# A change to a kernel

A Trainium2 kernel in raw Bass. Each change is traced through the code before it is run; then its result is given, and at the end why.

## The inputs

From the reference program:

~~~python
kernel_name = 'mk_seq_postln_d1_jaxref_r4_b56138'
_drawn_inputs = setup_inputs
def setup_inputs(seed: int=0):
    np.random.seed(seed)
    _w = jnp.asarray
    def _L0_attn_setup():
        import jax, jax.numpy as jnp
        import numpy as np
        import math
        D_MODEL = 512
        NUM_HEADS = 16
        HEAD_DIM = D_MODEL // NUM_HEADS
        key = jax.random.key(seed)
        k_x, k_wqkv, k_bqkv, k_wo, k_bo = jax.random.split(key, 5)
        B, S = (2, 512)
        scale = 1.0 / math.sqrt(D_MODEL)
        return {'x': jax.random.normal(k_x, (B, S, D_MODEL), dtype=jnp.float32), 'w_qkv': jax.random.normal(k_wqkv, (3 * D_MODEL, D_MODEL), dtype=jnp.float32) * scale, 'b_qkv': jax.random.normal(k_bqkv, (3 * D_MODEL,), dtype=jnp.float32) * 0.01, 'w_out': jax.random.normal(k_wo, (D_MODEL, D_MODEL), dtype=jnp.float32) * scale, 'b_out': jax.random.normal(k_bo, (D_MODEL,), dtype=jnp.float32) * 0.01}
    _L0_attn_in = _L0_attn_setup()
    def _L0_ffn_setup():
        import jax, jax.numpy as jnp
        import numpy as np
        ZERO_POINT = 128.0
        def _dequant(wq, scale):
            return (wq.astype(jnp.float32) - ZERO_POINT) * scale[:, None]
        key = jax.random.key(seed)
        ks = jax.random.split(key, 7)
        H, I = (512, 2048)
        B, S = (2, 512)
        hidden_state = jax.random.normal(ks[0], (B, S, H), dtype=jnp.float32)
        gate_w = jax.random.randint(ks[1], (I, H), 0, 64, dtype=jnp.int32)
        up_w = jax.random.randint(ks[2], (I, H), 0, 64, dtype=jnp.int32)
        down_w = jax.random.randint(ks[3], (H, I), 0, 64, dtype=jnp.int32)
        gate_scale = jax.random.uniform(ks[4], (I,), dtype=jnp.float32) * 0.02
        up_scale = jax.random.uniform(ks[5], (I,), dtype=jnp.float32) * 0.02
        down_scale = jax.random.uniform(ks[6], (H,), dtype=jnp.float32) * 0.02
        return {'hidden_state': hidden_state, 'gate_w': gate_w, 'gate_scale': gate_scale, 'up_w': up_w, 'up_scale': up_scale, 'down_w': down_w, 'down_scale': down_scale}
    _L0_ffn_in = _L0_ffn_setup()
    _d = {'L0_attn_x': _L0_attn_in['x'], 'L0_attn_w_qkv': _L0_attn_in['w_qkv'], 'L0_attn_b_qkv': _L0_attn_in['b_qkv'], 'L0_attn_w_out': _L0_attn_in['w_out'], 'L0_attn_b_out': _L0_attn_in['b_out'], 'L0_ffn_gate_w': _L0_ffn_in['gate_w'], 'L0_ffn_gate_scale': _L0_ffn_in['gate_scale'], 'L0_ffn_up_w': _L0_ffn_in['up_w'], 'L0_ffn_up_scale': _L0_ffn_in['up_scale'], 'L0_ffn_down_w': _L0_ffn_in['down_w'], 'L0_ffn_down_scale': _L0_ffn_in['down_scale']}
    _x0 = _d['L0_attn_x']
    _d['L0_attn_x'] = jax.random.normal(jax.random.fold_in(jax.random.key(seed), 1), (4, 512, 512), dtype=_x0.dtype)
    del _x0
    return _d
def setup_inputs(seed=0):
    import zlib
    import numpy as np
    out = dict(_drawn_inputs(seed))
    spreads = {}
    factors = {}
    for name, (base, spread) in spreads.items():
        noise = np.random.default_rng([zlib.crc32(name.encode()), seed]).standard_normal(out[name].shape)
        drawn = base * np.exp(spread * noise) if base else spread * noise
        out[name] = jnp.asarray(drawn.astype(out[name].dtype))
    for name, factor in factors.items():
        out[name] = (out[name] * factor).astype(out[name].dtype)
    return out
~~~

## The kernel

This version passes the check below. Parts that the changes do not touch are left out, as marked.

~~~python
import concourse.bass as bass
from concourse import mybir
from contextlib import ExitStack
from itertools import chain
def postln_block_kernel(nc: bass.Bass, x, w_qkv, b_qkv, w_out, b_out, gate_w, gate_scale, up_w, up_scale,
                        down_w, down_scale, out):
    F32, F32R, I32 = mybir.dt.float32, mybir.dt.float32r, mybir.dt.int32
    ALU, ACT = mybir.AluOpType, mybir.ActivationFunctionType
    P = 128
    B, S, D = x.shape
    HD = 32
    H = D // HD
    I = gate_w.shape[0]
    ND = D // P
    NT = S // P
    NI = I // P
    HG = P // HD
    NG = H // HG
    NE = 3 * D
# ... lines 20 to 22 left out
    STEPS = NT * HG
    X_STEPS = [8, 10, 12, 14]
    AHEAD = 2
# ... lines 26 to 31 stand in the diff
    STACK = 3 * HD
    STACK_DMAS = 6 * 16
    FRONT = ([("x", c) for c in range(ND)] + [("q", 0), ("k", 0)] + [("v", t) for t in range(NT)] +
             [("q", 1), ("k", 1)])
    def filling(first, ahead, g):
        jobs = [("q", g + 2), ("k", g + 2)] if ahead or g + 2 < NG else []
        if g == 0 and not first:
# ... lines 39 to 55 left out
        jobs = []
# ... lines 57 to 64 left out
    class Jobs:
# ... lines 66 to 68 left out
        def bank(self, *job):
            return self.place[job] % 2
        def done(self, *job):
            return self.batches * (PER_BATCH // 2) + self.place[job] // 2 + 1
# ... lines 73 to 75 left out
    def jobs_of(b, first, ahead):
        if first:
            return Jobs(0, batch_jobs(True, ahead), len(FRONT))
        return Jobs(b - 1, batch_jobs(False, ahead), len(FRONT) + IN_FIRST)
    def jobs_before(b):
        return Jobs(b - 1, batch_jobs(False, True), len(FRONT) + IN_FIRST - PER_BATCH)
    y1_dram = nc.dram_tensor("y1_scratch", (B * S, D), F32, kind="Internal").ap()
# ... lines 83 to 88 stand in the diff
    FIRST_PIECES = [("g", 0), ("u", 0)] + [("d", 0, t) for t in range(ND)]
    def pieces_at(i):
        r, t = i // TPR + 1, i % TPR
        return ([("g", i + 1), ("u", i + 1)] if i + 1 < NI else []) + [("d", r, t) if r < NI // TPR else ("y", t)]
    PIECES = FIRST_PIECES + [p for i in range(NI) for p in pieces_at(i)]
    WEIGHTS = [p for p in PIECES if p[0] != "y"]
    INTS = 10
    HIDS = NT
# ... lines 97 to 102 stand in the diff
    with ctx:
        def sb(name, shape, dt=F32, where=ctx):
            return where.enter_context(nc.sbuf_tensor(name, shape, dt))
        def sem(name):
            return ctx.enter_context(nc.semaphore(name))
        def sem_pair(name):
            return [sem(f"{name}{i}") for i in range(2)]
        ident = sb("ident", [P, P])
        x_tok = sb("x_tok", [P, NT, D])
# ... lines 112 to 117 stand in the diff
        ln_rstd = sb("ln_rstd", [P, NT])
        half_power = sb("half_power", [P, NT])
        att = ExitStack()
        q_stack = [sb(f"q_stack{i}", [STACK, HG, S], F32R, att) for i in range(2)]
        k_stack = [sb(f"k_stack{i}", [STACK, HG, S], F32R, att) for i in range(2)]
        wT_hi = sb("wT_hi", [P, ND, NE + D], F32R, att)
        wT_lo = sb("wT_lo", [P, ND, NE + D], F32R, att)
# ... lines 125 to 127 left out
        k_lo = sb("k_lo", [P, S], F32R, att)
        v_tok = sb("v_tok", [P, NT, D], F32, att)
        v_next = sb("v_next", [P, NT, D], F32, att)
        attT_hi = sb("attT_hi", [P, NG, S], F32R, att)
        attT_lo = sb("attT_lo", [P, NG, S], F32R, att)
        causal = sb("causal", [P, S], F32, att)
        row_max = sb("row_max", [P, NT, HG], F32, att)
# ... lines 135 to 143 stand in the diff
        P_WIDTH = [(qb + 1) * P for qb in range(NT)]
        P_FIRST = [HG * sum(P_WIDTH[:qb]) for qb in range(NT)]
        probs_sb = sb("probs_sb", [P, HG * sum(P_WIDTH)], F32, att)
        probs = [probs_sb[:, P_FIRST[qb]:P_FIRST[qb] + HG * P_WIDTH[qb]].rearrange("p (j k) -> p j k", j=HG)
                 for qb in range(NT)]
        probsT = sb("probsT", [P, 2, HG, P], F32, att)
        w_stage = [t.rearrange("p (s d) -> p s d", s=TPR) for t in
# ... lines 151 to 153 left out
        ffn = ExitStack()
        w_int = sb("w_int", [P, INTS, D], I32, ffn)
        w_shift = sb("w_shift", [P, SHIFTS, D], F32, ffn)
# ... lines 157 to 159 left out
        d_scaled = sb("d_scaled", [P, NT, D], F32, ffn)
        gateT = sb("gateT", [P, ND, I], F32R, ffn)
        upT = sb("upT", [P, ND, I], F32R, ffn)
        downT = sb("downT", [P, NI, D], F32R, ffn)
        yT_next = sb("yT_next", [P, ND, S], F32, ffn)
        silu = sb("silu", [P, 2, S], F32, ffn)
        hid = sb("hid", [P, 2, S], F32, ffn)
# ... lines 167 to 172 stand in the diff
        gate_acc, up_acc, down_acc = bank[0:4:2], bank[1:4:2], bank[4:8]
        piece_bank = [gate_acc[1], up_acc[1]]
        consts_ready = sem("consts_ready")
        pool_step = sem("pool_step")
        bias_loaded = sem("bias_loaded")
        w_first = [sem(f"w_first{s}") for s in range(TPR)]
# ... lines 179 to 185 left out
        pj_full = sem_pair("pj_full")
        pj_drained = sem_pair("pj_drained")
# ... lines 188 to 204 left out
        stat_done = sem("stat_done")
        mv_done = sem("mv_done")
        var_done = sem("var_done")
# ... lines 208 to 213 stand in the diff
        piece_full = sem("piece_full")
        fw_placed = sem("fw_placed")
        yT_kept = sem("yT_kept")
        y_loaded = sem("y_loaded")
        r_loaded = sem("r_loaded")
        yT_full = sem("yT_full")
        yT_hi_done = sem("yT_hi_done")
        yT_done = sem("yT_done")
        gate_full = sem("gate_full")
        up_full = sem("up_full")
        silu_done = sem("silu_done")
        hid_done = sem("hid_done")
        hid_hi_done = sem("hid_hi_done")
        hid_ready = sem("hid_ready")
        down_full = sem("down_full")
        d_done = sem("d_done")
# ... lines 230 to 236 left out
        def wait_alone(eng, sem, value):
            value = eng.to_reg(value) if not isinstance(value, int) else value
            eng.wait_ge(consts_ready, 1)
# ... lines 240 to 246 stand in the diff
            if kind == "u":
                return upT[:, :, n * P:(n + 1) * P]
            if kind == "d":
                return downT[:, TPR * n:TPR * (n + 1), piece[2] * P:(piece[2] + 1) * P]
            return yT_next[:, n, :].rearrange("p (t q) -> p t q", t=NT)
        def piece_evicted(piece):
            if piece[0] == "y":
                return yT_kept, piece[1] + 1
            return fw_placed, WEIGHTS.index(piece) + 1
        def evict_block(eng, parity, b, n, copy):
# ... lines 257 to 262 stand in the diff
        def by_row(wT, first):
            return wT[:, :, bass.ds(first, P)].rearrange("p c (d j) -> p c j d", j=HG)
        block = ctx.enter_context(nc.Block())
        @block.sync
        def _(sp):
            def load_w(r):
                src = w_qkv[r * TPR * P:(r + 1) * TPR * P, :] if r < NE // (TPR * P) else w_out
                sp.dma_start(w_stage[r], src.rearrange("(s p) d -> p s d", p=P)).then_inc(w_loaded[r], 16)
            for s in range(TPR):
                sp.dma_start(w_stage[0][:, s, :], w_qkv[s * P:(s + 1) * P, :]).then_inc(w_first[s], 16)
            load_w(1)
            sp.dma_start(x_tok[:, :, :], x_v[0]).then_inc(x_loaded, 16)
            with nc.allow_non_contiguous_dma(reason="a bias per partition"):
                for j in range(HG):
                    sp.dma_start(bias_qk[j:P:HG, :],
                                 b_qkv[0:2 * D].rearrange("(c j d) -> j d c", j=HG, d=HD)[j]).then_inc(bias_loaded, 16)
            sp.dma_start(bias_v[:, :], b_qkv[2 * D:3 * D].partition_broadcast(P)).then_inc(bias_loaded, 16)
            sp.dma_start(bias_o[:, :], b_out.partition_broadcast(P)).then_inc(bias_loaded, 16)
            for r in range(2, NROUND):
                load_w(r)
            sp.wait_ge(w_full, NROUND * TPR)
            sp.dma_start(z_tok[:, :, :], x_v[0]).then_inc(z_loaded, 16)
            def stack(jobs, b, r):
                wait_alone(sp, pj_drained[jobs.bank("k", r)], jobs.done("k", r))
                if r >= 2:
                    wait_alone(sp, score_full, b * (UNITS * HG) + (r - 1) * (NT * HG))
                for n, (qs, ks) in enumerate(((q_hi, k_hi), (q_hi, k_lo), (q_lo, k_hi))):
                    to = slice(HD * n, HD * (n + 1))
                    sp.dma_start(q_stack[r % 2][to, :, :].bitcast(F32), qs[:, :].bitcast(F32)).then_inc(stacked, 16)
                    sp.dma_start(k_stack[r % 2][to, :, :].bitcast(F32), ks[:, :].bitcast(F32)).then_inc(stacked, 16)
            stack(front_jobs, 0, 0)
            stack(front_jobs, 0, 1)
            def store_y1(b):
# ... lines 296 to 303 stand in the diff
                    sp.wait_ge(y1_stored, 16 * NT)
                    sp.dma_start(x_tok[:, :, :], y1_v[0]).then_inc(x_loaded, 16)
                for g in range(NG):
                    if ("k", g + 2) in jobs.place:
                        stack(jobs, b, g + 2)
                    if g == 0 and not first:
                        store_y1(b - 1)
# ... lines 311 to 316 stand in the diff
            batch(B - 1, False, False)
            def load_piece(m):
                kind, n = WEIGHTS[m][:2]
                if m >= INTS:
                    sp.wait_ge(fw_shifted, m - INTS + 1)
                src = gate_v[n] if kind == "g" else up_v[n] if kind == "u" else down_v[n, WEIGHTS[m][2]]
                sp.dma_start(w_int[:, m % INTS, :], src).then_inc(fw_loaded[m % INTS], 16)
            sp.wait_ge(score_full, B * UNITS * HG)
            for m in range(INTS):
                load_piece(m)
            with nc.allow_non_contiguous_dma(reason="a scale per partition"):
# ... lines 328 to 336 stand in the diff
            store_y1(B - 1)
            sp.wait_ge(y1_stored, 16 * B * NT)
            sp.dma_start(z_tok[:, :, :], y1_v[0]).then_inc(r_loaded, 16)
            def store_out(b):
                for t in range(NT):
                    wait_alone(sp, out_done, b * NT + t + 1)
                    sp.dma_start(of_batch(out_v, b)[:, t, :], z_tok[:, t, :]).then_inc(out_stored, 16)
            def ffn_batch(b, ahead):
                if ahead:
                    wait_alone(sp, yT_kept, b * ND)
                    sp.dma_start(x_tok[:, :, :], of_batch(y1_v, b + 1)).then_inc(y_loaded, 16)
                store_out(b - 1)
                wait_alone(sp, out_stored, b * (16 * NT))
                sp.dma_start(z_tok[:, :, :], of_batch(y1_v, b)).then_inc(r_loaded, 16)
# ... lines 351 to 356 left out
        def _(pool):
# ... lines 358 to 377 left out
                nc.gpsimd.tensor_tensor(attT_lo[:, g, :], attT[:, :], attT_hi[:, g, :].bitcast(F32),
                                        ALU.subtract).then_inc(att_ready, 1)
            def batch(b, first):
# ... lines 381 to 387 stand in the diff
                    if u == NORM_AT and not first:
                        apply_norm(b - 1)
                    if u == UNITS - NT:
                        pool.wait_ge(z_loaded, b * 16 + 16)
                        for t in range(NT):
                            last = nc.gpsimd.tensor_tensor(z_tok[:, t, :], z_tok[:, t, :], bias_o[:, :], ALU.add)
                        last.then_inc(res_ready, 1)
                att_lo(b, NG - 1)
# ... lines 396 to 401 stand in the diff
            for t in range(NT):
                pool.wait_ge(var2_done, B + t)
# ... lines 404 to 406 left out
        def _(act):
            act.wait_ge(consts_ready, 1)
            nc.scalar.activation(ln_rstd[:, :], half_power[:, :], ACT.Exp).then_inc(pT_evicted[0], 1)
            with act.Fori(0, NROUND // 2) as r:
                for s in range(TPR):
                    act.wait_ge(w_full, r * TPR + s + 1)
# ... lines 413 to 486 left out
                att_hi(jobs, b, NG - 1)
            batch(0, True, True)
# ... lines 489 to 497 stand in the diff
                nc.scalar.activation(silu[:, i % 2, :], bank[:, :], ACT.Silu,
                                     scale=g_scale[:, i:i + 1]).then_inc(silu_done, 1)
            def hidden_hi(b, i):
                act.wait_ge(hid_done, b * NI + i + 1)
                nc.scalar.activation(hid_hi[:, i % HIDS, :], hid[:, i % 2, :], ACT.Copy).then_inc(hid_hi_done, 1)
            def y_hi(b):
                act.wait_ge(up_full, (b + 1) * NI)
# ... lines 505 to 521 stand in the diff
                for n, i in enumerate(turns):
                    if isinstance(i, tuple):
                        for c in (i[1], i[1] + 1):
                            act.wait_ge(yT_full, (b - 1) * ND + c + 1)
                            nc.scalar.activation(yT_next[:, c, :], (gate_acc, up_acc)[c % 2][n % 2][:, :],
                                                 ACT.Copy).then_inc(yT_kept, 1)
                    else:
                        gate_out(b, i, gate_acc[n % 2])
                        hidden_hi(b, i)
                if ahead:
                    y_hi(b)
            with act.Fori(1, B - 1) as b:
                ffn_batch(b, True)
            ffn_batch(B - 1, False)
# ... lines 536 to 541 stand in the diff
                    first = r * (TPR * P) + s * P
                    dve.wait_ge(w_hi_done, r * TPR + s + 1)
                    nc.vector.tensor_tensor(by_row(wT_lo, first),
                                            w_bank[s][:, :].rearrange("p (c j d) -> p c j d", c=ND, j=HG),
                                            by_row(wT_hi, first).bitcast(F32), ALU.subtract).then_inc(w_free, 1)
            dve.wait_ge(bias_loaded, 16 * (HG + 2))
            dve.wait_ge(consts_ready, 1)
            def x_lo(jobs, count, c):
                dve.wait_ge(x_hi_done, count + c + 1)
                nc.vector.tensor_tensor(xT_lo[:, c, :], pj[jobs.bank("x", c)][:, :], xT_hi[:, c, :].bitcast(F32),
                                        ALU.subtract).then_inc(pj_drained[jobs.bank("x", c)], 1)
# ... lines 553 to 612 left out
            def outputs(jobs, kind, b, t):
                dve.wait_ge(pj_full[jobs.bank(kind, t)], jobs.done(kind, t))
                if t == 0:
                    dve.wait_ge(res_ready, b + 1)
                nc.vector.tensor_tensor(z_tok[:, t, :], pj[jobs.bank(kind, t)][:, :], z_tok[:, t, :],
                                        ALU.add).then_inc(pj_drained[jobs.bank(kind, t)], 1)
                dve.wait_ge(pj_drained[jobs.bank(kind, t)], jobs.done(kind, t))
                statistics(b, t, stat_done, mv_done)
            def shift_piece(m):
                dve.wait_ge(fw_loaded[m % INTS], 16 * (m // INTS + 1))
                if m >= SHIFTS:
                    dve.wait_ge(piece_full, PIECES.index(WEIGHTS[m - SHIFTS]) + 1)
                nc.vector.tensor_scalar(w_shift[:, m % SHIFTS, :], w_int[:, m % INTS, :], -ZERO_POINT, None,
                                        ALU.add).then_inc(fw_shifted, 1)
            def take(jobs, b, over):
                for kind, n in over:
                    if kind == "v":
# ... lines 630 to 635 stand in the diff
                    g, qb = divmod(u, NT)
                    for j in range(HG):
# ... lines 638 to 647 left out
                        for kind, n in over.get(u * HG + j, []):
                            if kind in "qk":
# ... lines 650 to 664 stand in the diff
            with dve.Fori(1, B - 1) as b:
                batch(b, False, True)
            batch(B - 1, False, False)
            def hidden(b, i, bank):
                dve.wait_ge(up_full, b * NI + i + 1)
                dve.wait_ge(silu_done, b * NI + i + 1)
                nc.vector.scalar_tensor_tensor(out=hid[:, i % 2, :], in0=bank[:, :], scalar=u_scale[:, i:i + 1],
                                               in1=silu[:, i % 2, :], op0=ALU.mult, op1=ALU.mult).then_inc(hid_done, 1)
                dve.wait_ge(hid_hi_done, b * NI + i + 1)
                nc.vector.tensor_tensor(hid_lo[:, i % HIDS, :], hid[:, i % 2, :], hid_hi[:, i % HIDS, :].bitcast(F32),
                                        ALU.subtract).then_inc(hid_ready, 1)
            def y_lo(b):
                for c in range(ND):
                    dve.wait_ge(yT_hi_done, b * ND + c + 1)
# ... lines 679 to 712 left out
            def ffn_batch(b, ahead):
                steps = finish(b - 1)
                for n, i in enumerate(turns_of(ahead)):
                    if not isinstance(i, tuple):
                        hidden(b, i, up_acc[n % 2])
                        next(steps, None)
                if ahead:
                    y_lo(b)
                    for t in range(NT):
                        drain_down(b, t)
# ... lines 723 to 735 left out
        def _(pe):
            pe.wait_ge(consts_ready, 1)
            def transpose_weights(r):
                for s in range(TPR):
# ... lines 740 to 742 left out
                    for c in range(ND):
                        last = nc.tensor.transpose(w_bank[s][:, c * P:(c + 1) * P], w_stage[r][:, s, c * P:(c + 1) * P],
# ... lines 745 to 750 left out
            def transpose_x(jobs, b, c):
                if c == 0:
                    pe.wait_ge(x_loaded, b * 16 + 16)
                acc = bank_for(jobs, "x", c)
                for t in range(NT):
                    last = nc.tensor.transpose(acc[:, t * P:(t + 1) * P], x_tok[:, t, c * P:(c + 1) * P], ident[:, :])
                last.then_inc(pj_full[jobs.bank("x", c)], 1)
            def project(jobs, x_jobs, r):
                for n, kind in enumerate("qk"):
                    acc = bank_for(jobs, kind, r)
                    e = slice(n * D + r % NG * P, n * D + (r % NG + 1) * P)
                    for c in range(ND):
                        if x_jobs is not None and n == 0:
                            pe.wait_ge(pj_drained[x_jobs.bank("x", c)], x_jobs.done("x", c))
                        first, final = c == 0, c == ND - 1
# ... lines 766 to 769 left out
                        last = nc.tensor.matmul(acc[:, :], wT_lo[:, c, e], xT_hi[:, c, :], start=False, stop=final)
# ... lines 771 to 773 left out
            def project_values(jobs, t):
                acc = bank_for(jobs, "v", t)
                tok = slice(t * P, (t + 1) * P)
                for c in range(ND):
                    for n, (a, w) in enumerate(((xT_hi, wT_hi), (xT_hi, wT_lo), (xT_lo, wT_hi))):
                        last = nc.tensor.matmul(acc[:, :], a[:, c, tok], w[:, c, 2 * D:3 * D], start=c == 0 and n == 0,
# ... lines 780 to 793 left out
            def transpose_block(b, u, kb):
# ... lines 795 to 797 left out
                for j in range(HG):
                    if kb == 0:
                        pe.wait_ge(exp_done, (b * UNITS + u) * HG + j + 1)
                    last = nc.tensor.transpose(pT[n % 2][:, j * P:(j + 1) * P], probs[qb][:, j, kb * P:(kb + 1) * P],
                                               ident[:, :])
                last.then_inc(pT_full, 1)
            def weighted_values(jobs, first, b, u, kb):
                n = block_of(u, kb)
                g, qb = divmod(u, NT)
                if qb == 0 and not (first and g < 2):
                    old, r = (jobs, g - 2) if g >= 2 else (jobs_before(b), g - 2 + NG)
                    pe.wait_ge(pj_drained[old.bank("r", r)], old.done("r", r))
# ... lines 810 to 812 left out
                for j in range(HG):
                    h = g * HG + j
                    last = nc.tensor.matmul(pv_acc[g % 2][j * HD:(j + 1) * HD, qb * P:(qb + 1) * P],
                                            v_tok[:, kb, h * HD:(h + 1) * HD], probsT[:, n % 2, j, :],
                                            start=kb == 0, stop=kb == qb)
                if qb == NT - 1 and kb == qb:
                    last.then_inc(pv_full, 1)
            def transpose_inverse(jobs, b, g):
                acc = bank_for(jobs, "r", g)
# ... lines 822 to 828 stand in the diff
            for c in range(ND):
                transpose_x(front_jobs, 0, c)
            pe.wait_ge(w_free, NROUND // 2 * TPR)
# ... lines 832 to 835 left out
            pe.wait_ge(w_free, NROUND * TPR)
# ... lines 837 to 846 left out
            def project_out(jobs, kind, b, t):
                acc = bank_for(jobs, kind, t)
                tok = slice(t * P, (t + 1) * P)
                for c in range(NG):
                    if t == 0:
                        pe.wait_ge(att_ready, b * NG + c + 1)
                    for n, (a, w) in enumerate(((attT_hi, wT_hi), (attT_hi, wT_lo), (attT_lo, wT_hi))):
                        last = nc.tensor.matmul(acc[:, :], a[:, c, tok], w[:, c, NE:NE + D], start=c == 0 and n == 0,
# ... lines 855 to 858 left out
            def batch(b, first, ahead):
                jobs = jobs_of(b, first, ahead)
                waiting = None
                for u in range(UNITS):
# ... lines 863 to 868 left out
                    for j in range(HG):
# ... lines 870 to 874 left out
                        if waiting:
                            weighted_values(jobs, first, b, *waiting)
# ... lines 877 to 883 left out
                weighted_values(jobs, first, b, *waiting)
# ... lines 885 to 887 left out
                            pass
            batch(0, True, True)
# ... lines 890 to 990 stand in the diff
    import numpy as _np
    import concourse.bacc as _bacc
# ... lines 993 to 1005 left out
~~~

## The check

Each version is built for the chip and then run in the instruction-level simulator with its race detector on. The run must end, and the outputs must be finite and agree with the reference within bounds. A version can fail by a data race, a semaphore race, a deadlock, NaN or inf, wrong values, a read of memory that it has not written, or a refusal by the build. The simulator fills memory that was never written with NaN and refuses most reads of bytes that still belong to an earlier tile.

## Change 1, to the kernel above

~~~diff
--- before.py
+++ after.py
@@ -26,6 +26,7 @@
     SCALE = float(HD) ** -0.5
     EPS = 1e-5
     ZERO_POINT = 128.0
+    EXACT = 4096
     FLOOR = -3.0e38
     TPR = 4
     NROUND = (NE + D) // (P * TPR)
@@ -83,6 +84,9 @@
     x_v = x.rearrange("b (t p) d -> b p t d", p=P)
     y1_v = y1_dram.rearrange("(b t p) d -> b p t d", p=P, t=NT)
     out_v = out.rearrange("b (t p) d -> b p t d", p=P)
+    assert NI // TPR == B
+    scan_v = [w.rearrange("(r t p) c -> r p t c", p=P, t=TPR) for w in (gate_w, up_w)] + [
+        down_w.rearrange("(t p) (r c) -> r p t c", p=P, c=TPR * P)]
     gate_v = gate_w.rearrange("(i p) d -> i p d", p=P)
     up_v = up_w.rearrange("(i p) d -> i p d", p=P)
     down_v = down_w.rearrange("(t p) (r c) -> r t p c", p=P, c=TPR * P)
@@ -97,6 +101,8 @@
     SHIFTS = 4
     TURNS = list(range(9)) + [("y", 0)] + list(range(9, 12)) + [("y", 2)] + list(range(12, NI))
     LAST = B - 1
+    SCAN_UNITS = [10, 13]
+    SCANS = len(scan_v) * TPR
     def of_batch(view, b):
         return view[bass.ds(b, 1)].rearrange("o p t d -> (o p) t d")
     ctx = ExitStack()
@@ -112,6 +118,9 @@
         xT_hi = sb("xT_hi", [P, ND, S], F32R)
         xT_lo = sb("xT_lo", [P, ND, S], F32R)
         z_tok = sb("z_tok", [P, NT, D])
+        scan_rows = sb("scan_rows", [P, 1])
+        scan_top = sb("scan_top", [1, 1])
+        wide_flag = sb("wide_flag", [1, 1], I32)
         ln_stat = sb("ln_stat", [P, NT, 6])
         ln_mv = sb("ln_mv", [P, NT, 2])
         ln_var = sb("ln_var", [P, NT])
@@ -135,9 +144,10 @@
         neg_max = sb("neg_max", [P, NT, HG], F32, att)
         row_sum = sb("row_sum", [P, NT, HG], F32, att)
         inv_sum = sb("inv_sum", [P, 2, NT, HG], F32, att)
-        inv_wide = sb("inv_wide", [P, 2, NT, HG, HD], F32, att)
+        inv_wide = sb("inv_wide", [P, NT + 1, HG, HD], F32, att)
         invT = sb("invT", [P, S], F32, att)
         attT = sb("attT", [P, S], F32, att)
+        scan_or = sb("scan_or", [P, TPR * P], I32, att)
         bias_qk = sb("bias_qk", [P, 2 * NG], F32, att)
         bias_v = sb("bias_v", [P, D], F32, att)
         bias_o = sb("bias_o", [P, D], F32, att)
@@ -167,6 +177,13 @@
         hid_hi = sb("hid_hi", [P, HIDS, S], F32R, ffn)
         hid_lo = sb("hid_lo", [P, HIDS, S], F32R, ffn)
         ffn.close()
+        raw = ExitStack()
+        sb("ahead_of_weights", [P, (INTS + SHIFTS + 1 + NT) * D + 2 * NI], F32, raw)
+        gateT_wide = sb("gateT_wide", [P, ND, I], F32, raw)
+        upT_wide = sb("upT_wide", [P, ND, I], F32, raw)
+        downT_wide = sb("downT_wide", [P, NI, D], F32, raw)
+        raw.close()
+        exact_weights, wide_weights = (gateT, upT, downT), (gateT_wide, upT_wide, downT_wide)
         bank = [ctx.enter_context(nc.psum_tensor(f"bank{i}", [P, 512], F32)) for i in range(8)]
         pj, score, pT, pv_acc = bank[0:2], bank[2:4], bank[4:6], bank[6:8]
         w_bank = bank[2:6]
@@ -208,6 +225,11 @@
         rstd_done = sem("rstd_done")
         y1_done = sem("y1_done")
         y1_stored = sem("y1_stored")
+        scan_loaded = sem("scan_loaded")
+        scanned = sem("scanned")
+        scan_bits = sem("scan_bits")
+        scan_top_done = sem("scan_top_done")
+        scan_done = sem("scan_done")
         scales_loaded = sem("scales_loaded")
         fw_loaded = [sem(f"fw_loaded{i}") for i in range(INTS)]
         fw_shifted = sem("fw_shifted")
@@ -240,7 +262,8 @@
             eng.wait_ge(sem, value)
         def turns_of(ahead):
             return TURNS if ahead else list(range(NI))
-        def piece_place(piece):
+        def piece_place(piece, weights):
+            gateT, upT, downT = weights
             kind, n = piece[:2]
             if kind == "g":
                 return gateT[:, :, n * P:(n + 1) * P]
@@ -257,6 +280,8 @@
             eng.wait_ge(pT_full, b * (NG * BLOCKS) + n + 1)
             copy(probsT[:, n % 2, :, :], pT[parity][:, :].rearrange("p (j q) -> p j q", j=HG)).then_inc(
                 pT_evicted[parity], 1)
+        def wide_place(g, qb):
+            return qb if qb else NT * (g % 2)
         def block_of(u, kb):
             g, qb = divmod(u, NT)
             return g * BLOCKS + qb * (qb + 1) // 2 + kb
@@ -296,8 +321,14 @@
                 for t in range(NT):
                     wait_alone(sp, y1_done, b * NT + t + 1)
                     sp.dma_start(of_batch(y1_v, b)[:, t, :], z_tok[:, t, :]).then_inc(y1_stored, 16)
+            def load_scan(b, k):
+                if k > 0:
+                    wait_alone(sp, scanned, b * SCANS + k * TPR)
+                sp.dma_start(x_tok[:, :, :].bitcast(I32), of_batch(scan_v[k], b)).then_inc(scan_loaded, 16)
             def batch(b, first, ahead):
                 jobs = jobs_of(b, first, ahead)
+                if not first:
+                    wait_alone(sp, scanned, b * SCANS)
                 if ahead:
                     sp.dma_start(x_tok[:, :, :], of_batch(x_v, b + 1)).then_inc(x_loaded, 16)
                 else:
@@ -311,6 +342,11 @@
                     if g == 1 and not first:
                         wait_alone(sp, y1_stored, b * (16 * NT))
                         sp.dma_start(z_tok[:, :, :], of_batch(x_v, b)).then_inc(z_loaded, 16)
+                    if g == 1:
+                        for c in range(ND - 2, ND):
+                            wait_alone(sp, pj_full[jobs.bank("x", c)], jobs.done("x", c))
+                    if g >= 1:
+                        load_scan(b, g - 1)
             batch(0, True, True)
             with sp.Fori(1, B - 1) as b:
                 batch(b, False, True)
@@ -328,9 +364,7 @@
                 sp.dma_start(g_scale[:, :], gate_scale.rearrange("(c p) -> p c", p=P)).then_inc(scales_loaded, 16)
                 sp.dma_start(u_scale[:, :], up_scale.rearrange("(c p) -> p c", p=P)).then_inc(scales_loaded, 16)
             sp.dma_start(d_scale[:, :], down_scale.partition_broadcast(P)).then_inc(scales_loaded, 16)
-            last_jobs = jobs_of(B - 1, False, False)
-            for c in range(ND - 2, ND):
-                sp.wait_ge(pj_full[last_jobs.bank("x", c)], last_jobs.done("x", c))
+            sp.wait_ge(scanned, B * SCANS)
             sp.dma_start(x_tok[:, :, :], y1_v[1]).then_inc(y_loaded, 16)
             for m in range(INTS, len(WEIGHTS)):
                 load_piece(m)
@@ -381,7 +415,7 @@
                 for u in range(UNITS):
                     g, qb = divmod(u, NT)
                     wait_alone(pool, inv_done, b * UNITS + u + 1)
-                    nc.gpsimd.tensor_copy(inv_wide[:, g % 2, qb, :, :],
+                    nc.gpsimd.tensor_copy(inv_wide[:, wide_place(g, qb), :, :],
                                           inv_sum[:, g % 2, qb, :].unsqueeze(2).broadcast_to((P, HG, HD))).then_inc(inv_widened, 1)
                     if g > 0 and qb == 0:
                         att_lo(b, g - 1)
@@ -396,6 +430,10 @@
             batch(0, True)
             with pool.Fori(1, B) as b:
                 batch(b, False)
+            pool.wait_ge(scan_bits, 3)
+            nc.gpsimd.tensor_reduce(scan_top[:, :], scan_rows[:, :], mybir.AxisListType.XYZWC, ALU.max).then_inc(scan_top_done, 1)
+            pool.wait_ge(scan_top_done, 1)
+            nc.gpsimd.tensor_scalar(wide_flag[:, :], scan_top[:, :], 0.0, None, ALU.is_gt).then_inc(scan_done, 1)
             apply_norm(B - 1)
             with pool.Fori(0, B - 1) as b:
                 root(b, var2_done, rstd2_done)
@@ -489,9 +527,10 @@
             with act.Fori(1, B - 1) as b:
                 batch(b, False, True)
             batch(B - 1, False, False)
-            def evict_piece(n):
+            def evict_piece(n, weights):
                 act.wait_ge(piece_full, n + 1)
-                nc.scalar.activation(piece_place(PIECES[n]), piece_bank[n % 2][:, :].rearrange("p (c e) -> p c e", c=TPR),
+                nc.scalar.activation(piece_place(PIECES[n], weights),
+                                     piece_bank[n % 2][:, :].rearrange("p (c e) -> p c e", c=TPR),
                                      ACT.Copy).then_inc(piece_evicted(PIECES[n])[0], 1)
             def gate_out(b, i, bank):
                 act.wait_ge(gate_full, b * NI + i + 1)
@@ -505,17 +544,24 @@
                 for c in range(ND):
                     act.wait_ge(yT_kept, b * ND + c + 1)
                     nc.scalar.activation(xT_hi[:, c, :], yT_next[:, c, :], ACT.Copy).then_inc(yT_hi_done, 1)
-            for n in range(len(FIRST_PIECES)):
-                evict_piece(n)
-            act.wait_ge(scales_loaded, 48)
-            n = len(FIRST_PIECES)
-            for i in range(NI):
-                gate_out(0, i, gate_acc[0])
-                evict_piece(n)
-                hidden_hi(0, i)
-                for m in range(1, len(pieces_at(i))):
-                    evict_piece(n + m)
-                n += len(pieces_at(i))
+            def first_batch(weights):
+                for n in range(len(FIRST_PIECES)):
+                    evict_piece(n, weights)
+                act.wait_ge(scales_loaded, 48)
+                n = len(FIRST_PIECES)
+                for i in range(NI):
+                    gate_out(0, i, gate_acc[0])
+                    evict_piece(n, weights)
+                    hidden_hi(0, i)
+                    for m in range(1, len(pieces_at(i))):
+                        evict_piece(n + m, weights)
+                    n += len(pieces_at(i))
+            act.wait_ge(scan_done, 1)
+            wide = act.value_load(wide_flag[0:1, 0:1], min_val=0, max_val=1)
+            with act.If(wide < 1):
+                first_batch(exact_weights)
+            with act.If(wide > 0):
+                first_batch(wide_weights)
             y_hi(0)
             def ffn_batch(b, ahead):
                 turns = turns_of(ahead)
@@ -536,6 +582,7 @@
         @block.vector
         def _(dve):
             nc.vector.memset(ln_stat[:, :, :], 0.0).then_inc(pT_evicted[1], 1)
+            nc.vector.memset(scan_or[:, :], 0).then_inc(scan_bits, 1)
             nc.vector.memset(ln_mv[:, :, :], 0.0).then_inc(d_done, 1)
             with dve.Fori(0, NROUND // 2) as r:
                 for s in range(TPR):
@@ -630,6 +677,12 @@
                         values(jobs, n)
                     if kind == "o":
                         outputs(jobs, kind, b - 1, n)
+            def scan(b, n):
+                dve.wait_ge(scan_loaded, (b * len(scan_v) + n // TPR + 1) * 16)
+                if n or not (isinstance(b, int) and b == 0):
+                    wait_alone(dve, scanned, b * SCANS + n)
+                nc.vector.tensor_tensor(scan_or[:, :], scan_or[:, :], x_tok[:, n % TPR, :].bitcast(I32),
+                                        ALU.bitwise_or).then_inc(scanned, 1)
             def batch(b, first, ahead):
                 jobs, over = jobs_of(b, first, ahead), filled(first, ahead)
                 for u in range(UNITS):
@@ -650,15 +703,24 @@
                                 qk_lo(jobs, b, kind, n)
                         if g == NG - 3 and s - 1 in X_STEPS:
                             x_lo(jobs, (b + 1) * ND, X_STEPS.index(s - 1))
+                        if u in SCAN_UNITS:
+                            scan(b, SCAN_UNITS.index(u) * TPR + j)
                     if ahead or u + AHEAD < UNITS:
                         negate_max(b, u + AHEAD)
                     if u == NORM_AT - 1 and not first:
                         variance(b - 1, mv_done, var_done)
                 take(jobs, b, over.get(UNITS * HG, []))
                 normalise(jobs, b, NG - 1)
+                for n in range(len(SCAN_UNITS) * TPR, SCANS):
+                    scan(b, n)
                 if not ahead:
                     for m in range(SHIFTS):
                         shift_piece(m)
+                    dve.wait_ge(scanned, B * SCANS)
+                    nc.vector.tensor_scalar(scan_or[:, :], scan_or[:, :], EXACT.bit_length() - 1, None,
+                                            ALU.logical_shift_right).then_inc(scan_bits, 1)
+                    dve.wait_ge(scan_bits, 2)
+                    nc.vector.tensor_reduce(scan_rows[:, :], scan_or[:, :], mybir.AxisListType.X, ALU.max).then_inc(scan_bits, 1)
                     for t in range(NT):
                         outputs(jobs, "f", b, t)
             batch(0, True, True)
@@ -822,7 +884,7 @@
                 pe.wait_ge(inv_widened, b * UNITS + (g + 1) * NT)
                 for qb in range(NT):
                     last = nc.tensor.transpose(acc[:, qb * P:(qb + 1) * P],
-                                               inv_wide[:, g % 2, qb, :, :].rearrange("p j d -> p (j d)"), ident[:, :])
+                                               inv_wide[:, wide_place(g, qb), :, :].rearrange("p j d -> p (j d)"), ident[:, :])
                 last.then_inc(pj_full[jobs.bank("r", g)], 1)
             for r in range(NROUND // 2):
                 transpose_weights(r)
@@ -890,101 +952,108 @@
             with pe.Fori(1, B - 1) as b:
                 batch(b, False, True)
             batch(B - 1, False, False)
-            last_jobs = jobs_of(B - 1, False, False)
-            def transpose_y(b, c, acc):
-                if c == 0:
-                    pe.wait_ge(y_loaded, b * 16)
-                for t in range(NT):
-                    last = nc.tensor.transpose(acc[:, t * P:(t + 1) * P], x_tok[:, t, c * P:(c + 1) * P], ident[:, :])
-                return last
-            def transpose_piece(n):
-                piece = PIECES[n]
-                if n >= 2:
-                    pe.wait_ge(*piece_evicted(PIECES[n - 2]))
-                acc = piece_bank[n % 2]
-                if piece[0] == "y":
-                    transpose_y(1, piece[1], acc).then_inc(piece_full, 1)
-                    return
-                m = WEIGHTS.index(piece)
-                pe.wait_ge(fw_shifted, m + 1)
-                for c in range(TPR):
-                    last = nc.tensor.transpose(acc[:, c * P:(c + 1) * P], w_shift[:, m % SHIFTS, c * P:(c + 1) * P],
-                                               ident[:, :])
-                last.then_inc(piece_full, 1)
-            def gate_up(b, i, n, arrived):
-                cols = slice(i * P, (i + 1) * P)
-                for kind, w, acc, full in (("g", gateT, gate_acc, gate_full), ("u", upT, up_acc, up_full)):
-                    if isinstance(b, int) and b == 0:
-                        pe.wait_ge(*piece_evicted((kind, i)))
-                    for c in range(ND):
-                        if i == 0 and kind == "g":
-                            arrived(c)
-                        nc.tensor.matmul(acc[n][:, :], w[:, c, cols], xT_hi[:, c, :], start=c == 0, stop=False)
-                        last = nc.tensor.matmul(acc[n][:, :], w[:, c, cols], xT_lo[:, c, :], start=False, stop=c == ND - 1)
-                    last.then_inc(full, 1)
-            def down_block(b, i, t):
-                tok = slice(t * P, (t + 1) * P)
-                nc.tensor.matmul(down_acc[t][:, :], hid_hi[:, i % HIDS, tok], downT[:, i, :], start=i == 0, stop=False)
-                return nc.tensor.matmul(down_acc[t][:, :], hid_lo[:, i % HIDS, tok], downT[:, i, :], start=False,
-                                        stop=i == NI - 1)
-            def down(b, i):
-                pe.wait_ge(hid_ready, b * NI + i + 1)
-                if i == 0:
-                    pe.wait_ge(d_done, b * NT + 1)
-                for t in range(NT):
-                    last = down_block(b, i, t)
-                last.then_inc(down_full, 1)
-            for t in range(NT - 2, NT):
-                pe.wait_ge(pj_drained[last_jobs.bank("f", t)], last_jobs.done("f", t))
-            n = 0
-            for piece in FIRST_PIECES:
-                transpose_piece(n)
-                n += 1
-            for i in range(NI):
-                if i >= 1:
-                    pe.wait_ge(hid_done, i)
-                gate_up(0, i, 0, lambda c: pe.wait_ge(pj_drained[last_jobs.bank("x", c)], last_jobs.done("x", c)))
-                for piece in pieces_at(i)[:-1]:
+            def ffn(w_gate, w_up, w_down, form):
+                last_jobs = jobs_of(B - 1, False, False)
+                def transpose_y(b, c, acc):
+                    if c == 0:
+                        pe.wait_ge(y_loaded, b * 16)
+                    for t in range(NT):
+                        last = nc.tensor.transpose(acc[:, t * P:(t + 1) * P], x_tok[:, t, c * P:(c + 1) * P], ident[:, :])
+                    return last
+                def transpose_piece(n):
+                    piece = PIECES[n]
+                    if n >= 2:
+                        pe.wait_ge(*piece_evicted(PIECES[n - 2]))
+                    acc = piece_bank[n % 2]
+                    if piece[0] == "y":
+                        transpose_y(1, piece[1], acc).then_inc(piece_full, 1)
+                        return
+                    m = WEIGHTS.index(piece)
+                    pe.wait_ge(fw_shifted, m + 1)
+                    for c in range(TPR):
+                        last = nc.tensor.transpose(acc[:, c * P:(c + 1) * P], w_shift[:, m % SHIFTS, c * P:(c + 1) * P],
+                                                   ident[:, :])
+                    last.then_inc(piece_full, 1)
+                def gate_up(b, i, n, arrived):
+                    cols = slice(i * P, (i + 1) * P)
+                    for kind, w, acc, full in (("g", w_gate, gate_acc, gate_full), ("u", w_up, up_acc, up_full)):
+                        if isinstance(b, int) and b == 0:
+                            pe.wait_ge(*piece_evicted((kind, i)))
+                        for c in range(ND):
+                            if i == 0 and kind == "g":
+                                arrived(c)
+                            nc.tensor.matmul(acc[n][:, :], w[:, c, cols], form(xT_hi[:, c, :]), start=c == 0, stop=False)
+                            last = nc.tensor.matmul(acc[n][:, :], w[:, c, cols], form(xT_lo[:, c, :]), start=False, stop=c == ND - 1)
+                        last.then_inc(full, 1)
+                def down_block(b, i, t):
+                    tok = slice(t * P, (t + 1) * P)
+                    nc.tensor.matmul(down_acc[t][:, :], form(hid_hi[:, i % HIDS, tok]), w_down[:, i, :], start=i == 0, stop=False)
+                    return nc.tensor.matmul(down_acc[t][:, :], form(hid_lo[:, i % HIDS, tok]), w_down[:, i, :], start=False,
+                                            stop=i == NI - 1)
+                def down(b, i):
+                    pe.wait_ge(hid_ready, b * NI + i + 1)
+                    if i == 0:
+                        pe.wait_ge(d_done, b * NT + 1)
+                    for t in range(NT):
+                        last = down_block(b, i, t)
+                    last.then_inc(down_full, 1)
+                for t in range(NT - 2, NT):
+                    pe.wait_ge(pj_drained[last_jobs.bank("f", t)], last_jobs.done("f", t))
+                n = 0
+                for piece in FIRST_PIECES:
                     transpose_piece(n)
                     n += 1
-                if i >= 1:
-                    if (i - 1) % TPR == 0:
-                        pe.wait_ge(*piece_evicted(("d", (i - 1) // TPR, ND - 1)))
-                    down(0, i - 1)
-                transpose_piece(n)
-                n += 1
-            down(0, NI - 1)
-            pe.wait_ge(yT_kept, ND)
-            def ffn_batch(b, ahead):
-                turns = turns_of(ahead)
-                for n, i in enumerate(turns):
-                    if n >= 2:
-                        before = turns[n - 2]
-                        if isinstance(before, tuple):
-                            pe.wait_ge(yT_kept, b * ND + before[1] + 2)
-                        else:
-                            pe.wait_ge(hid_done, b * NI + before + 1)
-                    if isinstance(i, tuple):
-                        for c in (i[1], i[1] + 1):
-                            transpose_y(b + 1, c, (gate_acc, up_acc)[c % 2][n % 2]).then_inc(yT_full, 1)
-                        continue
-                    gate_up(b, i, n % 2, lambda c: pe.wait_ge(yT_done, (b - 1) * ND + c + 1))
-                    if i >= 1 and (ahead or i - 1 < NI - NT):
-                        down(b, i - 1)
-                if ahead:
-                    down(b, NI - 1)
-            with pe.Fori(1, B - 1) as b:
-                ffn_batch(b, True)
-            ffn_batch(B - 1, False)
-            for t in range(2):
-                for i in range(NI - NT, NI - 1):
-                    pe.wait_ge(hid_ready, LAST * NI + i + 1)
-                    down_block(LAST, i, t)
-            pe.wait_ge(hid_ready, LAST * NI + NI)
-            for t in range(NT):
-                for i in range(NI - 1 if t < 2 else NI - NT, NI):
-                    last = down_block(LAST, i, t)
-                last.then_inc(down_full, 1)
+                for i in range(NI):
+                    if i >= 1:
+                        pe.wait_ge(hid_done, i)
+                    gate_up(0, i, 0, lambda c: pe.wait_ge(pj_drained[last_jobs.bank("x", c)], last_jobs.done("x", c)))
+                    for piece in pieces_at(i)[:-1]:
+                        transpose_piece(n)
+                        n += 1
+                    if i >= 1:
+                        if (i - 1) % TPR == 0:
+                            pe.wait_ge(*piece_evicted(("d", (i - 1) // TPR, ND - 1)))
+                        down(0, i - 1)
+                    transpose_piece(n)
+                    n += 1
+                down(0, NI - 1)
+                pe.wait_ge(yT_kept, ND)
+                def ffn_batch(b, ahead):
+                    turns = turns_of(ahead)
+                    for n, i in enumerate(turns):
+                        if n >= 2:
+                            before = turns[n - 2]
+                            if isinstance(before, tuple):
+                                pe.wait_ge(yT_kept, b * ND + before[1] + 2)
+                            else:
+                                pe.wait_ge(hid_done, b * NI + before + 1)
+                        if isinstance(i, tuple):
+                            for c in (i[1], i[1] + 1):
+                                transpose_y(b + 1, c, (gate_acc, up_acc)[c % 2][n % 2]).then_inc(yT_full, 1)
+                            continue
+                        gate_up(b, i, n % 2, lambda c: pe.wait_ge(yT_done, (b - 1) * ND + c + 1))
+                        if i >= 1 and (ahead or i - 1 < NI - NT):
+                            down(b, i - 1)
+                    if ahead:
+                        down(b, NI - 1)
+                with pe.Fori(1, B - 1) as b:
+                    ffn_batch(b, True)
+                ffn_batch(B - 1, False)
+                for t in range(2):
+                    for i in range(NI - NT, NI - 1):
+                        pe.wait_ge(hid_ready, LAST * NI + i + 1)
+                        down_block(LAST, i, t)
+                pe.wait_ge(hid_ready, LAST * NI + NI)
+                for t in range(NT):
+                    for i in range(NI - 1 if t < 2 else NI - NT, NI):
+                        last = down_block(LAST, i, t)
+                    last.then_inc(down_full, 1)
+            pe.wait_ge(scan_done, 1)
+            wide = pe.value_load(wide_flag[0:1, 0:1], min_val=0, max_val=1)
+            with pe.If(wide < 1):
+                ffn(*exact_weights, lambda operand: operand)
+            with pe.If(wide > 0):
+                ffn(*wide_weights, lambda operand: operand.bitcast(F32))
 _INS = ['L0_attn_x', 'L0_attn_w_qkv', 'L0_attn_b_qkv', 'L0_attn_w_out', 'L0_attn_b_out', 'L0_ffn_gate_w',
         'L0_ffn_gate_scale', 'L0_ffn_up_w', 'L0_ffn_up_scale', 'L0_ffn_down_w', 'L0_ffn_down_scale']
 def kernel(**inputs):
~~~

### Trace

1. The diff in order.
   - Constants: `EXACT = 4096`, `scan_v`, `SCAN_UNITS = [10, 13]`, `SCANS = 12`.
   - Buffers: `scan_rows`, `scan_top`, `wide_flag` and `scan_or` are new, `inv_wide` shrinks from 8 to 5 slots, and `raw` adds F32 aliases of the FFN weights.
   - Five semaphores: `scan_loaded`, `scanned`, `scan_bits`, `scan_top_done`, `scan_done`.
   - `piece_place` takes the weights; `wide_place` is new.
   - SP: `load_scan` into `x_tok`, plus new waits around it. The old waits on `pj_full` move from the tail into each batch.
   - Pool: the `inv_wide` index, a partition reduction and the flag.
   - ACT and PE: a register load and two `If` branches each.
   - DVE: a memset, twelve scans per batch, a shift and a reduction.

2. Space, added in bytes per partition. Common part: `ident` 512, `x_tok`, `xT_hi`, `xT_lo`, `z_tok` 4 × 8192, the LN buffers 176, new small ones 12: 33,468. Attention part: stacks 32,768; `wT_hi`, `wT_lo` 65,536; `k_lo` and three unprinted lines, taken as like buffers, 8192; `v_tok`, `v_next`, `attT_hi`, `attT_lo` 32,768; `causal` 2048; statistics 320; `inv_wide` 2560; `invT`, `attT` 4096; `scan_or` 2048; biases 4128; `probs_sb` 1280·4·4 = 20,480; `probsT` 4096. That is 179,040, so 212,508 in all. Rounding small tensors to 32 bytes adds about 130. The Trainium skill puts the usable size at about 208 KiB, 212,992. The net growth of about 0.5 KiB fits, narrowly.

3. Do the `raw` tensors sit on the originals? Ahead of `gateT` stand `w_int` 10·D, `w_shift` 4·D, the scales 2·NI + D and `d_scaled` 4·D. `(INTS + SHIFTS + 1 + NT) * D + 2 * NI` gives 19·512 + 32 floats, the same. Its end, 39,040 + 98,304 = 137,344, lies inside the FFN area.

4. `inv_wide`: slots 1..3 are now shared by all g; qb 0 alternates between slots 0 and 4. Can Pool overwrite slot 1 for g=1 while PE transposes g=0? Pool at u=4 writes slot 4, then runs `att_lo(b, g - 1)`, which reads the `attT` of group 0. That value is normalised with the transposed inverses, so it exists only after PE read slots 0..3. Slot 1 is written at u=5. Slot 0 comes back at g=2, after `att_lo` of group 0. Across batches, `att_lo(b, NG - 1)` comes before the next u=0, which writes slot 0. The waits inside `att_lo` are unprinted, but its printed subtraction must follow that data.

5. `x_tok` lifetime. In batch 0, SP loads x[1]; PE transposes it in group 1. At g=1 SP waits on `pj_full` for x chunks 2 and 3, then `load_scan(0, 0)`. PE starts and completes its matmuls in order, so all transposes have read by then. `load_scan(0, 1)` waits `scanned` ≥ 4, `load_scan(0, 2)` waits ≥ 8, and batch 1's x load waits ≥ 12. In batch 3 the values are 36, 40, 44, and the tail waits 48 before `y1_v[1]`. Each overwrite of scanned data is closed by the DVE reads.

6. Can `scan_loaded` be met by the wrong DMA? The DVE waits 16, 32, 48 in batch 0. Each DMA is issued only after the preceding piece was scanned, so never two are in flight. Batch 3 waits (9+k+1)·16. The counts agree.

7. Deadlock search. DVE at u=10 needs load 0. SP reaches it after `stack` of 3, the z load and the x transposes of group 1. Stack 3 waits `score_full` for groups 0 and 1, which is past by u=10. The z load waits for y1 of the previous batch, which comes from `apply_norm` at `NORM_AT`; that value is not printed. The z load is needed by Pool at u=12 in the passing code, so `NORM_AT` is below 12; 11, or perhaps 10, would jam. No printed line shows that.
   At g=2, SP does stack 4 (scores through u=11, scored two units ahead), then waits for 4 scans, made at u=10, and loads for u=13. At g=3, stack 5 waits for all 64 scores, and the last load feeds scans 8..11. These stand after `take(...UNITS * HG)` and `normalise`, so k5 is drained first.

8. SP's new wait at batch start, `scanned` ≥ b·12, delays stack 2 of that batch. Its first user is u=8, while the awaited scans are the end of the previous DVE batch, which need no stack 2. No cycle.

9. `scan_or`: the memset increments `scan_bits`, and the first scan has no wait on it. Is this a same-engine race? The DVE queue is strict FIFO by the Trainium skill, but the skill also warns that DRAIN does not make a read after write safe. Between them DVE runs its `w_free` subtractions, on which PE waits before its later rounds; DVE then waits on PE's and ACT's results. The memset thus lies behind many later DVE completions carried round through PE. Later scans each wait `scanned`; b=0 n=1 waits 1, b=3 n=0 waits 36. Closed.

10. The tail. DVE waits 48, shifts in place (bits 2), waits 2, reduces (bits 3). Pool waits 3, reduces over partitions into `scan_top`, waits 1, writes `wide_flag`, then `scan_done`. GpSimd reads SBUF only and can reduce across partitions. Shifts and ORs are raw-bit operations on the DVE, exact on int32. Weights are 0..63, so the OR is at most 63, shifted by 12 gives 0, and the flag is 0.

11. Views: gate and up give r = 2048/512 = 4 with [128, 4, 512]; down gives columns 4·512 with rows (4, 128). Each matches `x_tok` as I32, so the DMA casts nothing, and the assert holds at 16/4 = 4.

12. Does FFN data overwrite `scan_or` early? It starts near attention offset 148,288, under `silu` and `hid`. ACT writes `silu` only after its `scan_done` wait, and `hid` follows `silu_done`. The `w_int` loads reach only the stacks, whose scores were awaited. `w_shift` lies under `k_stack`.

13. Branches: PE and ACT both wait `scan_done` and read the same flag, so both take exact. That path keeps the old order, bitcasts nothing and uses F32R with F32R. The wide path pairs F32 weights with F32 bitcasts, legal in type. The removed tail waits for `pj_full` are replaced by those in each batch; the `pj_drained` waits for "f" stay in `ffn`.

14. Weighing: no certain fault appears. Left over are the narrow space margin, the unprinted `NORM_AT`, and acceptance of a register branch around PE loops. The riskiest new access is the scan DMA into `x_tok`, closed by `wait_alone(sp, pj_full[...])` and the `scanned` waits. The forecast is a pass.

Verdict before the run: it passes the check (chance of passing: 79 in 100).

### Result

The version passed the check.

## Why change 1 passed

A near version read memory that it had not written, or went out of bounds:

~~~text
RuntimeError: Attempt to read data for sbuf tensor gateT (id: 53) accessed memory that's potentially conflicting with
  - gateT_raw (line 111, 
~~~

From that version to this one (the hunks that bear on the fault; 2 others are left out):

~~~diff
--- before.py
+++ after.py
@@ -180,8 +180,9 @@
         raw = ExitStack()
         sb("ahead_of_weights", [P, (INTS + SHIFTS + 1 + NT) * D + 2 * NI], F32, raw)
-        gateT_raw = sb("gateT_raw", [P, ND, I], F32, raw)
-        upT_raw = sb("upT_raw", [P, ND, I], F32, raw)
-        downT_raw = sb("downT_raw", [P, NI, D], F32, raw)
+        gateT_wide = sb("gateT_wide", [P, ND, I], F32, raw)
+        upT_wide = sb("upT_wide", [P, ND, I], F32, raw)
+        downT_wide = sb("downT_wide", [P, NI, D], F32, raw)
         raw.close()
+        exact_weights, wide_weights = (gateT, upT, downT), (gateT_wide, upT_wide, downT_wide)
         bank = [ctx.enter_context(nc.psum_tensor(f"bank{i}", [P, 512], F32)) for i in range(8)]
         pj, score, pT, pv_acc = bank[0:2], bank[2:4], bank[4:6], bank[6:8]
@@ -262,12 +263,13 @@
         def turns_of(ahead):
             return TURNS if ahead else list(range(NI))
-        def piece_place(piece):
+        def piece_place(piece, weights):
+            gateT, upT, downT = weights
             kind, n = piece[:2]
             if kind == "g":
-                return gateT_raw[:, :, n * P:(n + 1) * P]
+                return gateT[:, :, n * P:(n + 1) * P]
             if kind == "u":
-                return upT_raw[:, :, n * P:(n + 1) * P]
+                return upT[:, :, n * P:(n + 1) * P]
             if kind == "d":
-                return downT_raw[:, TPR * n:TPR * (n + 1), piece[2] * P:(piece[2] + 1) * P]
+                return downT[:, TPR * n:TPR * (n + 1), piece[2] * P:(piece[2] + 1) * P]
             return yT_next[:, n, :].rearrange("p (t q) -> p t q", t=NT)
         def piece_evicted(piece):
@@ -526,7 +528,8 @@
                 batch(b, False, True)
             batch(B - 1, False, False)
-            def evict_piece(n):
+            def evict_piece(n, weights):
                 act.wait_ge(piece_full, n + 1)
-                nc.scalar.activation(piece_place(PIECES[n]), piece_bank[n % 2][:, :].rearrange("p (c e) -> p c e", c=TPR),
+                nc.scalar.activation(piece_place(PIECES[n], weights),
+                                     piece_bank[n % 2][:, :].rearrange("p (c e) -> p c e", c=TPR),
                                      ACT.Copy).then_inc(piece_evicted(PIECES[n])[0], 1)
             def gate_out(b, i, bank):
@@ -542,15 +545,22 @@
                     act.wait_ge(yT_kept, b * ND + c + 1)
                     nc.scalar.activation(xT_hi[:, c, :], yT_next[:, c, :], ACT.Copy).then_inc(yT_hi_done, 1)
-            for n in range(len(FIRST_PIECES)):
-                evict_piece(n)
-            act.wait_ge(scales_loaded, 48)
-            n = len(FIRST_PIECES)
-            for i in range(NI):
-                gate_out(0, i, gate_acc[0])
-                evict_piece(n)
-                hidden_hi(0, i)
-                for m in range(1, len(pieces_at(i))):
-                    evict_piece(n + m)
-                n += len(pieces_at(i))
+            def first_batch(weights):
+                for n in range(len(FIRST_PIECES)):
+                    evict_piece(n, weights)
+                act.wait_ge(scales_loaded, 48)
+                n = len(FIRST_PIECES)
+                for i in range(NI):
+                    gate_out(0, i, gate_acc[0])
+                    evict_piece(n, weights)
+                    hidden_hi(0, i)
+                    for m in range(1, len(pieces_at(i))):
+                        evict_piece(n + m, weights)
+                    n += len(pieces_at(i))
+            act.wait_ge(scan_done, 1)
+            wide = act.value_load(wide_flag[0:1, 0:1], min_val=0, max_val=1)
+            with act.If(wide < 1):
+                first_batch(exact_weights)
+            with act.If(wide > 0):
+                first_batch(wide_weights)
             y_hi(0)
             def ffn_batch(b, ahead):
@@ -1040,9 +1050,9 @@
                     last.then_inc(down_full, 1)
             pe.wait_ge(scan_done, 1)
-            wide = pe.value_load(wide_weights[0:1, 0:1], min_val=0, max_val=1)
+            wide = pe.value_load(wide_flag[0:1, 0:1], min_val=0, max_val=1)
             with pe.If(wide < 1):
-                ffn(gateT, upT, downT, lambda operand: operand)
+                ffn(*exact_weights, lambda operand: operand)
             with pe.If(wide > 0):
-                ffn(gateT_raw, upT_raw, downT_raw, lambda operand: operand.bitcast(F32))
+                ffn(*wide_weights, lambda operand: operand.bitcast(F32))
 _INS = ['L0_attn_x', 'L0_attn_w_qkv', 'L0_attn_b_qkv', 'L0_attn_w_out', 'L0_attn_b_out', 'L0_ffn_gate_w',
         'L0_ffn_gate_scale', 'L0_ffn_up_w', 'L0_ffn_up_scale', 'L0_ffn_down_w', 'L0_ffn_down_scale']
~~~

The place most easily broken is the name under which ACT writes the FFN weights. `gateT` and `gateT_wide` cover the same bytes: 19·512 + 32 floats stand ahead of each. Placement is therefore equal, but the simulator follows which tensor wrote the bytes.

In the near version `piece_place` always returned the weight pieces as slices of `gateT_raw`, `upT_raw` and `downT_raw`. The weights are 0..63, so the OR shifted right by 12 is 0, the flag is 0, and PE ran `ffn(gateT, upT, downT, ...)`. Its first weight read named `gateT` while `gateT_raw` had written the bytes, and the message names exactly these two tensors.

Here ACT waits `scan_done`, loads `wide_flag`, and `with act.If(wide < 1):` runs `first_batch(exact_weights)`. PE loads the same flag and runs `ffn(*exact_weights, ...)`. Writer and reader share one name on each branch. The wide branch is not run.

The deciding rule, that most reads, these matmul weight reads among them, must name the tensor that wrote the bytes, comes from the message and the stated check, not from a skill page. Whether the near version would harm a chip run is not shown.

The trace in hindsight. The forecast was right. Step 13 came nearest: "PE and ACT both wait `scan_done` and read the same flag, so both take exact." It did not say that weights written under one alias may not be read by the matmuls under the other; step 3 compared only addresses.

Step 7 is right that `NORM_AT` is below 12, but its reason does not show it: Pool tests `if u == NORM_AT and not first` before `if u == UNITS - NT`. The bound comes from the stacks. SP runs `store_y1(b - 1)`, which waits for `y1_done`, at g=0, before it stacks group 3 at g=1. The scores of u=12 need that stack, and Pool waits for `inv_done` of u=12 before it tests `NORM_AT`, so 12 would have jammed even before the change.

Steps 2, 4 and 7 rested on left-out lines. The pass settles the space margin, the `NORM_AT` doubt and the build's acceptance of PE loops inside a register branch.

To carry over. When a change overlays a second tensor of another dtype on the same SBUF bytes and chooses between them by a flag, check on each branch that the writing engine and the reading engine use the same tensor name, since for most reads, a matmul's weights among them, equal addresses do not satisfy the simulator.
